# A change to a kernel

A Trainium2 kernel in raw Bass for eight cores. Each change is traced through the code before it is run; then its result is given, and at the end why.

## The inputs

The reference program's inputs, by name, type and shape, before any split over the cores:

~~~text
x: float32 [64, 64, 112, 112]
L0_conv_weight: float32 [64, 64]
L0_conv_bias: float32 [64]
L0_conv_offsets: int32 [64, 2]
L1_conv_weights: float32 [64, 8]
~~~

## The kernel

This version passes the check below.

~~~python
from contextlib import ExitStack
import concourse.bass as bass
from concourse import mybir
import numpy as np
CORES = 8
P = 128
C = 64
BATCH, H, W = 64, 112, 112
IMAGES = BATCH // CORES
HALVES = P // C
HALF_ROWS = H // HALVES
HALF = HALF_ROWS * W
IMAGE = C * H * W
SHARE = IMAGES * IMAGE
NORM_GROUPS = 32
MEMBERS = P // NORM_GROUPS
PAD = 3
HALO = -(-(PAD * W + PAD) // 64) * 64
BANK = 512
PIECE = 4 * W
PIECES = HALF // PIECE
GROUP_PIECES = 2
GROUP = GROUP_PIECES * PIECE
GROUPS = HALF // GROUP
CHUNK_GROUPS = ((0, 2), (2, 4), (4, 6), (6, 7))
CHUNKS = len(CHUNK_GROUPS)
IMAGE_BUFS = 5
SHIFT_BUFS = 2
SLOTS = 3
LAYER1_AFTER = [(0,) * GROUPS, (0, 0, 0, 0, 2, 1, 1)] + [(0, 0, 1, 2, 2, 1, 1)] * (IMAGES - 3) \
    + [(0, 0, 1, 0, 0, 2, 0)]
STATS_PIECES = [(0, 0, 0, 1, 2, 2, 2), (2, 4, 1, 2, 5, 0, 0)] + [(1, 0, 2, 5, 6, 0, 0)] * (IMAGES - 3) + [(0,) * GROUPS]
PIECES_BETWEEN = (1, 2)
LAYER1_BETWEEN = 2
LAST_STATS_AFTER, LAST_ROOT_AFTER = 2, 3
EPS = 1e-5
assert HALF % GROUP == 0 and PIECE <= BANK and all(sum(pieces) == PIECES for pieces in STATS_PIECES[1:-1])
assert IMAGES * IMAGE + 2 * HALO < 1 << 24
TAPS = 8
TAP_STRIDE = TAPS // 2
TAP_COLUMNS = P + (TAPS - 1) * HALVES
IDENTITY, SAME_GROUP, FIRST_TAP = 0, P, 2 * P
PARITY = FIRST_TAP + TAP_COLUMNS
ROW_LIMIT = PARITY + HALVES
SIGNS = ROW_LIMIT + HALVES
W0_ROW = SIGNS + MEMBERS - 1
W1_ROW = W0_ROW + C
BIAS = W1_ROW + TAPS
PARAMETERS = BIAS + 1
def chunk_of(g):
    return next(j for j, (first, end) in enumerate(CHUNK_GROUPS) if first <= g < end)
def chunk_span(j):
    first, end = CHUNK_GROUPS[j]
    return slice(first * GROUP, end * GROUP)
def build(nc, x, offsets, parameters, out):
    f32, i32 = mybir.dt.float32, mybir.dt.int32
    ALU, ACT, AX = mybir.AluOpType, mybir.ActivationFunctionType, mybir.AxisListType.X
    x_images = x[HALO:HALO + SHARE].rearrange("(n p f) -> n p f", n=IMAGES, p=P)
    x_elements = x.rearrange("(n o) -> n o", o=1)
    out_images = out.rearrange("b c h w -> (b c h w)").rearrange("(n p f) -> n p f", n=IMAGES, p=P)
    with ExitStack() as ctx:
        def sb(name, shape, dt=f32):
            return ctx.enter_context(nc.sbuf_tensor(name, shape, dt))
        def sem(name):
            return ctx.enter_context(nc.semaphore(name))
        images = [sb(f"images{b}", [P, HALF]) for b in range(IMAGE_BUFS)]
        shifted = [sb(f"shifted{s}", [P, HALF]) for s in range(SHIFT_BUFS)]
        square_out = sb("square_out", [P, GROUP])
        params = sb("params", [P, PARAMETERS])
        group_mean = sb("group_mean", [P, P])
        group_share = sb("group_share", [P, P])
        w0_blocks = sb("w0_blocks", [P, P])
        w1_diagonals = sb("w1_diagonals", [P, TAPS, P])
        w1_blocks = sb("w1_blocks", [P, P])
        w0_scaled = sb("w0_scaled", [P, 2, P])
        w1_scaled = sb("w1_scaled", [P, 2, P])
        bias0 = sb("bias0", [P, 2, 1])
        bias1 = sb("bias1", [P, 2, 1])
        shift_guess = sb("shift_guess", [P, 2, 1])
        group_bias = sb("group_bias", [P, 1])
        bn = sb("bn", [P, PIECES, 6])
        moments = sb("moments", [P, MEMBERS + 1])
        x1_sums = sb("x1_sums", [P, 2, 2, GROUPS])
        x1_totals = sb("x1_totals", [P, 2])
        x_stats_g = sb("x_stats_g", [P, 2, MEMBERS + 1])
        x1_stats_g = sb("x1_stats_g", [P, 2])
        small = sb("small", [P, 2, 6])
        offs = sb("offs", [P, 2], i32)
        offs_f = sb("offs_f", [P, 2])
        flat_shift = sb("flat_shift", [P, 2])
        start = sb("start", [P, GROUPS], i32)
        index = sb("index", [P, IMAGES, GROUPS], i32)
        col_mask = sb("col_mask", [P, 2, PAD], i32)
        row_mask = sb("row_mask", [P, 2, PAD], i32)
        slots = [ctx.enter_context(nc.psum_tensor(f"slot{s}", [P, GROUP_PIECES, BANK], f32)) for s in range(SLOTS)]
        stats_ps = ctx.enter_context(nc.psum_tensor("stats_ps", [P, BANK], f32))
        mean_ps = ctx.enter_context(nc.psum_tensor("mean_ps", [P, BANK], f32))
        params_loaded, offsets_loaded = sem("params_loaded"), sem("offsets_loaded")
        matrices_ready, w1_spread, w1_placed = sem("matrices_ready"), sem("w1_spread"), sem("w1_placed")
        w1_taken = sem("w1_taken")
        starts_ready, index_ready = sem("starts_ready"), sem("index_ready")
        x_loaded = [[sem(f"x_loaded{b}_{j}") for j in range(CHUNKS)] for b in range(IMAGE_BUFS)]
        stored = [[sem(f"stored{b}_{j}") for j in range(CHUNKS)] for b in range(IMAGE_BUFS)]
        gathered = [[sem(f"gathered{s}_{j}") for j in range(CHUNKS)] for s in range(SHIFT_BUFS)]
        edges_fixed = sem("edges_fixed")
        l0_filled, l1_filled = sem("l0_filled"), sem("l1_filled")
        l0_added, l1_evacuated = sem("l0_added"), sem("l1_evacuated")
        squares_summed = sem("squares_summed")
        moments_ready, stats_ready = sem("moments_ready"), sem("stats_ready")
        variance_ready, root_ready = sem("variance_ready"), sem("root_ready")
        weights_ready, mean_ready, bias_ready = sem("weights_ready"), sem("mean_ready"), sem("bias_ready")
        masks_ready = sem("masks_ready")
        dve_step = sem("dve_step")
        identity = params[:, IDENTITY:IDENTITY + P]
        same_group = params[:, SAME_GROUP:SAME_GROUP + P]
        def column(at):
            return params[:, at:at + 1]
        bias_in = column(BIAS)
        def image(n):
            return images[n % IMAGE_BUFS]
        def image_uses(n):
            return n // IMAGE_BUFS + 1
        def shift_buf(n):
            return shifted[n % SHIFT_BUFS]
        def group(t, g):
            return t[:, g * GROUP:(g + 1) * GROUP].rearrange("p (b c) -> p b c", b=GROUP_PIECES)
        def products_in(slot):
            return slots[slot][:, :, 0:PIECE]
        chains = [("x", 0), ("x1", 0), ("x", 1)]
        for n in range(2, IMAGES):
            chains += [("x", n), ("x1", n - 1)]
        chains.append(("x1", IMAGES - 1))
        def x_chain(n):
            return chains.index(("x", n))
        def x1_chain(n):
            return chains.index(("x1", n))
        TOTAL = IMAGES * GROUPS
        following = {}
        order, done = [], 0
        for n in range(IMAGES):
            for g in range(GROUPS):
                count = LAYER1_AFTER[n][g]
                following[n, g] = range(done, done + count)
                order += [(0, n * GROUPS + g)] + [(1, t) for t in following[n, g]]
                done += count
            if n == 0:
                between = range(LAYER1_BETWEEN)
                order += [(1, t) for t in between]
                done = LAYER1_BETWEEN
        rest = range(done, TOTAL)
        order += [(1, t) for t in rest]
        place = {item: k for k, item in enumerate(order)}
        def slot_of(layer, t):
            return place[layer, t] % SLOTS
        block = ctx.enter_context(nc.Block())
        @block.sync
        def _(sp):
            def load(n):
                for j in range(CHUNKS):
                    if n >= IMAGE_BUFS:
                        sp.wait_ge(stored[n % IMAGE_BUFS][j], 16 * image_uses(n - IMAGE_BUFS))
                    sp.dma_start(image(n)[:, chunk_span(j)], x_images[n, :, chunk_span(j)]) \
                        .then_inc(x_loaded[n % IMAGE_BUFS][j], 16)
            def store(n):
                for j, (first, end) in enumerate(CHUNK_GROUPS):
                    sp.wait_ge(l1_evacuated, n * GROUPS + end)
                    sp.dma_start(out_images[n, :, chunk_span(j)], image(n)[:, chunk_span(j)]) \
                        .then_inc(stored[n % IMAGE_BUFS][j], 16)
            sp.dma_start(offs[:], offsets[:, :]).then_inc(offsets_loaded, 16)
            sp.dma_start(params[:], parameters[:, :]).then_inc(params_loaded, 16)
            for n in range(IMAGES):
                if n > 0:
                    sp.wait_ge(gathered[(n - 1) % SHIFT_BUFS][0], 16 * ((n - 1) // SHIFT_BUFS + 1))
                load(n)
                if n + 1 >= IMAGE_BUFS and n + 1 < IMAGES:
                    store(n + 1 - IMAGE_BUFS)
            sp.wait_ge(gathered[(IMAGES - 1) % SHIFT_BUFS][CHUNKS // 2 - 1], 16 * ((IMAGES - 1) // SHIFT_BUFS + 1))
            for n in range(IMAGES - IMAGE_BUFS, IMAGES):
                store(n)
            for b in range(IMAGE_BUFS):
                for j in range(CHUNKS):
                    sp.wait_ge(stored[b][j], 16 * len(range(b, IMAGES, IMAGE_BUFS)))
        @block.gpsimd
        def _(pool):
            nc.gpsimd.iota(start[:], [[GROUP, GROUPS]], base=HALO, channel_multiplier=HALF).then_inc(starts_ready, 1)
            pool.wait_ge(params_loaded, 16)
            for j in range(TAPS):
                nc.gpsimd.tensor_scalar(w1_diagonals[:, j, :], identity, column(W1_ROW + j), None, ALU.mult) \
                    .then_inc(w1_spread, 1)
            for n in range(IMAGES):
                pool.wait_ge(index_ready, n + 1)
                if n > 0:
                    pool.wait_ge(x_loaded[n % IMAGE_BUFS][0], 16 * image_uses(n))
                for j, (first, end) in enumerate(CHUNK_GROUPS):
                    if n >= SHIFT_BUFS:
                        pool.wait_ge(l0_filled, (n - SHIFT_BUFS) * GROUPS + end)
                    nc.gpsimd.indirect_dma_start(
                        shift_buf(n)[:, chunk_span(j)], None, x_elements,
                        bass.IndirectOffsetOnAxis(ap=index[:, n, first:first + 1], axis=0)) \
                        .then_inc(gathered[n % SHIFT_BUFS][j], 16)
        @block.scalar
        def _(act):
            def square(n, g):
                t = n * GROUPS + g
                act.wait_ge(l0_added, t + 1)
                if t > 0:
                    act.wait_ge(squares_summed, t)
                nc.scalar.activation(group(square_out, 0), group(image(n), g), ACT.Square,
                                     bias=shift_guess[:, n % 2, :],
                                     accum_out=x1_sums[:, n % 2, 1, g:g + 1]).then_inc(squares_summed, 1)
            def layer1(t):
                n, g = divmod(t, GROUPS)
                if g == 0:
                    act.wait_ge(bias_ready, x1_chain(n) + 1)
                act.wait_ge(l1_filled, t + 1)
                nc.scalar.activation(group(image(n), g), products_in(slot_of(1, t)), ACT.Identity,
                                     bias=bias1[:, n % 2, :]).then_inc(l1_evacuated, 1)
            def root(number, layer):
                act.wait_ge(variance_ready, number + 1)
                nc.scalar.activation(small[:, layer, 2:3], small[:, layer, 1:2], ACT.Sqrt).then_inc(root_ready, 1)
            act.wait_ge(w1_placed, 1)
            nc.scalar.activation(w1_blocks[:], mean_ps[:, 0:P], ACT.Identity).then_inc(w1_taken, 1)
            root(0, 0)
            for n in range(IMAGES):
                for g in range(GROUPS):
                    if g == 2 and n > 1:
                        root(x1_chain(n - 1), 1)
                    if g == GROUPS - 1 and 0 < n < IMAGES - 1:
                        root(x_chain(n + 1), 0)
                    if g > 0:
                        square(n, g - 1)
                    elif n > 1:
                        square(n - 1, GROUPS - 1)
                    for t in following[n, g]:
                        layer1(t)
                if n == 0:
                    square(0, GROUPS - 1)
                    root(x1_chain(0), 1)
                    for t in between:
                        if t == 0:
                            root(x_chain(1), 0)
                        layer1(t)
            square(IMAGES - 1, GROUPS - 1)
            for t in rest:
                if t == rest[0] + LAST_ROOT_AFTER:
                    root(x1_chain(IMAGES - 1), 1)
                layer1(t)
        @block.vector
        def _(dve):
            steps = 0
            def then(ins):
                nonlocal steps
                steps += 1
                ins.then_inc(dve_step, 1)
                dve.wait_ge(dve_step, steps)
            V = nc.vector
            dve.wait_ge(offsets_loaded, 16)
            then(V.tensor_copy(offs_f[:], offs[:]))
            then(V.scalar_tensor_tensor(flat_shift[:, 0:1], offs_f[:, 0:1], float(W), offs_f[:, 1:2],
                                        ALU.mult, ALU.add))
            dve.wait_ge(starts_ready, 1)
            for n in range(IMAGES):
                V.tensor_scalar(index[:, n, :], start[:], flat_shift[:, 0:1], float(n * IMAGE), ALU.add, ALU.add) \
                    .then_inc(index_ready, 1)
            dve.wait_ge(params_loaded, 16)
            for k in range(PAD):
                V.tensor_scalar(row_mask[:, 0, k:k + 1], offs_f[:, 0:1], float(k), column(ROW_LIMIT),
                                ALU.add, ALU.is_lt)
                V.tensor_scalar(row_mask[:, 1, k:k + 1], offs_f[:, 0:1], float(k), column(ROW_LIMIT + 1),
                                ALU.add, ALU.is_gt)
                V.tensor_scalar(col_mask[:, 0, k:k + 1], offs_f[:, 1:2], float(k), 0.0, ALU.add, ALU.is_lt)
                last = V.tensor_scalar(col_mask[:, 1, k:k + 1], offs_f[:, 1:2], float(k), float(PAD - 1),
                                       ALU.add, ALU.is_gt)
            then(last)
            V.tensor_scalar(group_mean[:], same_group, 1 / MEMBERS, None, ALU.mult)
            V.tensor_scalar(group_share[:], same_group, 1 / (MEMBERS * HALF), None, ALU.mult).then_inc(matrices_ready, 1)
            by_half = w0_blocks[:].rearrange("p (o h) -> p h o", h=HALVES)
            for h in range(HALVES):
                ins = V.tensor_scalar(by_half[:, h, :], params[:, W0_ROW:W0_ROW + C], column(PARITY + h), None, ALU.mult)
            then(ins)
            def x_stats(n, k):
                first = k * PIECE // GROUP
                if k * PIECE == chunk_span(chunk_of(first)).start:
                    dve.wait_ge(x_loaded[n % IMAGE_BUFS][chunk_of(first)], 16 * image_uses(n))
                return V.bn_stats(bn[:, k, :], image(n)[:, k * PIECE:(k + 1) * PIECE])
            def x_moments():
                then(V.bn_aggr(moments[:, 0:2], bn[:].rearrange("p k s -> p (k s)")))
                V.tensor_scalar(moments[:, 2:MEMBERS + 1], params[:, SIGNS:SIGNS + MEMBERS - 1], moments[:, 0:1], None,
                                ALU.mult).then_inc(moments_ready, 1)
            def x_variance(n):
                s, stats = small[:, 0, :], x_stats_g[:, n % 2, :]
                dve.wait_ge(stats_ready, x_chain(n) + 1)
                then(V.tensor_copy(stats, stats_ps[:, 0:MEMBERS + 1]))
                V.scalar_tensor_tensor(shift_guess[:, n % 2, :], stats[:, 0:1], -1.0, group_bias[:],
                                       ALU.mult, ALU.subtract)
                contrasts = stats[:, 2:MEMBERS + 1]
                then(V.scalar_tensor_tensor(s[:, 3:MEMBERS + 2], contrasts, 1.0, contrasts, ALU.mult, ALU.mult,
                                            accum_out=s[:, 0:1]))
                V.tensor_scalar(s[:, 1:2], s[:, 0:1], stats[:, 1:2], EPS, ALU.add, ALU.add) \
                    .then_inc(variance_ready, 1)
            def x1_moments(n):
                dve.wait_ge(squares_summed, (n + 1) * GROUPS)
                V.reduce_sum(x1_totals[:], x1_sums[:, n % 2, :, :], AX).then_inc(moments_ready, 1)
            def x1_variance(n):
                s = small[:, 1, :]
                dve.wait_ge(stats_ready, x1_chain(n) + 1)
                then(V.tensor_copy(x1_stats_g[:], stats_ps[:, 0:2]))
                then(V.tensor_tensor(s[:, 0:1], x1_stats_g[:, 0:1], shift_guess[:, n % 2, :], ALU.add))
                then(V.scalar_tensor_tensor(s[:, 4:5], s[:, 0:1], s[:, 0:1], x1_stats_g[:, 1:2],
                                            ALU.mult, ALU.subtract))
                V.tensor_scalar(s[:, 1:2], s[:, 4:5], -1.0, EPS, ALU.mult, ALU.add).then_inc(variance_ready, 1)
            def weights(number, layer, n):
                s = small[:, layer, :]
                dve.wait_ge(root_ready, number + 1)
                then(V.reciprocal(s[:, 0:1], s[:, 2:3]))
                then(V.scalar_tensor_tensor(s[:, 3:4], s[:, 0:1], s[:, 1:2], s[:, 0:1], ALU.mult, ALU.mult))
                then(V.tensor_scalar(s[:, 4:5], s[:, 3:4], -0.5, 1.5, ALU.mult, ALU.add))
                if layer == 0:
                    V.tensor_scalar(w0_scaled[:, n % 2, :], w0_blocks[:], s[:, 0:1], s[:, 4:5], ALU.mult, ALU.mult) \
                        .then_inc(weights_ready, 1)
                else:
                    then(V.tensor_tensor(s[:, 3:4], s[:, 0:1], s[:, 4:5], ALU.mult))
                    V.scalar_tensor_tensor(w1_scaled[:, n % 2, :], w1_blocks[:], s[:, 3:4], identity,
                                           ALU.mult, ALU.add).then_inc(weights_ready, 1)
            def bias(number, layer, n):
                dve.wait_ge(mean_ready, number + 1)
                if layer == 0:
                    ins = V.tensor_tensor(bias0[:, n % 2, :], bias_in, mean_ps[:, 0:1], ALU.subtract)
                else:
                    ins = V.tensor_tensor(bias1[:, n % 2, :], x1_stats_g[:, 0:1], mean_ps[:, 0:1], ALU.subtract)
                ins.then_inc(bias_ready, 1)
                if layer == 0:
                    dve.wait_ge(bias_ready, number + 1)
            def edge(n, j):
                dve.wait_ge(gathered[n % SHIFT_BUFS][j], 16 * (n // SHIFT_BUFS + 1))
                mean = x_stats_g[:, n % 2, 0:1].unsqueeze(2)
                here = chunk_span(j)
                rows = (here.stop - here.start) // W
                for side, at in ((0, 0), (1, HALF - PAD * W)):
                    if here.start <= at < here.stop:
                        outer = shift_buf(n)[:, at:at + PAD * W].rearrange("p (h w) -> p h w", w=W)
                        then(V.copy_predicated(outer, row_mask[:, side, :].unsqueeze(2).to_broadcast([P, PAD, W]),
                                               mean.to_broadcast([P, PAD, W])))
                columns = bass.AP(tensor=shift_buf(n), offset=here.start,
                                  ap=[[HALF, P], [W, rows], [W - PAD, 2], [1, PAD]])
                V.copy_predicated(
                    columns, col_mask[:].unsqueeze(1).to_broadcast([P, rows, 2, PAD]),
                    mean.unsqueeze(3).to_broadcast([P, rows, 2, PAD])).then_inc(edges_fixed, 1)
            def layer0(n, g):
                t = n * GROUPS + g
                dve.wait_ge(l0_filled, t + 1)
                V.scalar_tensor_tensor(group(image(n), g), products_in(slot_of(0, t)), bias0[:, n % 2, :],
                                       group(image(n), g), ALU.add, ALU.add,
                                       accum_out=x1_sums[:, n % 2, 0, g:g + 1]).then_inc(l0_added, 1)
            for k in range(PIECES):
                ins = x_stats(0, k)
            then(ins)
            x_moments()
            dve.wait_ge(stats_ready, 1)
            then(V.tensor_copy(group_bias[:], stats_ps[:, MEMBERS + 1:MEMBERS + 2]))
            x_variance(0)
            weights(0, 0, 0)
            edge(0, 0)
            bias(0, 0, 0)
            def next_pieces(n, first, end):
                for k in range(first, end):
                    ins = x_stats(n, k)
                    if k == PIECES - 1:
                        then(ins)
                        x_moments()
            for n in range(IMAGES):
                has_next = n + 1 < IMAGES
                taken = 0
                for g in range(GROUPS):
                    if g == GROUPS - 1 and n > 0 and has_next:
                        x_variance(n + 1)
                        edge(n + 1, 0)
                        weights(x_chain(n + 1), 0, n + 1)
                    layer0(n, g)
                    if g + 2 < GROUPS and g + 2 == CHUNK_GROUPS[chunk_of(g + 2)][0]:
                        edge(n, chunk_of(g + 2))
                    if n > 1:
                        if g == 0:
                            x1_moments(n - 1)
                        if g == 1:
                            x1_variance(n - 1)
                        if g == 2:
                            weights(x1_chain(n - 1), 1, n - 1)
                        if g == 3:
                            bias(x1_chain(n - 1), 1, n - 1)
                    if has_next:
                        next_pieces(n + 1, taken, taken + STATS_PIECES[n][g])
                        taken += STATS_PIECES[n][g]
                        if g == GROUPS - 1 and n > 0:
                            bias(x_chain(n + 1), 0, n + 1)
                if n == 0:
                    x1_moments(0)
                    next_pieces(1, taken, taken + PIECES_BETWEEN[0])
                    taken += PIECES_BETWEEN[0]
                    x1_variance(0)
                    next_pieces(1, taken, taken + PIECES_BETWEEN[1])
                    taken += PIECES_BETWEEN[1]
                    dve.wait_ge(w1_taken, 1)
                    weights(x1_chain(0), 1, 0)
                    bias(x1_chain(0), 1, 0)
                    next_pieces(1, taken, PIECES)
                    x_variance(1)
                    edge(1, 0)
                    weights(x_chain(1), 0, 1)
                    bias(x_chain(1), 0, 1)
            x1_moments(IMAGES - 1)
            x1_variance(IMAGES - 1)
            weights(x1_chain(IMAGES - 1), 1, IMAGES - 1)
            bias(x1_chain(IMAGES - 1), 1, IMAGES - 1)
        @block.tensor
        def _(pe):
            def products(weight, source, g, slot):
                from_, into = group(source, g), products_in(slot)
                for k in range(GROUP_PIECES):
                    ins = nc.tensor.matmul(into[:, k, :], weight, from_[:, k, :], start=True, stop=True)
                return ins
            def slot_free(layer, t):
                before = place[layer, t] - SLOTS
                if before >= 0:
                    used_by, number = order[before]
                    pe.wait_ge(l1_evacuated if used_by else l0_added, number + 1)
            def layer0(n, g):
                t = n * GROUPS + g
                if g == 0:
                    pe.wait_ge(weights_ready, x_chain(n) + 1)
                if g == CHUNK_GROUPS[chunk_of(g)][0]:
                    pe.wait_ge(edges_fixed, n * CHUNKS + chunk_of(g) + 1)
                slot_free(0, t)
                products(w0_scaled[:, n % 2, :], shift_buf(n), g, slot_of(0, t)).then_inc(l0_filled, 1)
            def layer1(t):
                n, g = divmod(t, GROUPS)
                if g == 0:
                    pe.wait_ge(weights_ready, x1_chain(n) + 1)
                slot_free(1, t)
                products(w1_scaled[:, n % 2, :], image(n), g, slot_of(1, t)).then_inc(l1_filled, 1)
            def x_group_stats(number):
                pe.wait_ge(moments_ready, number + 1)
                if number > 0:
                    pe.wait_ge(bias_ready, number)
                nc.tensor.matmul(stats_ps[:, 0:MEMBERS + 1], group_mean[:], moments[:], start=True, stop=True) \
                    .then_inc(stats_ready, 1)
            def x1_group_stats(number):
                pe.wait_ge(moments_ready, number + 1)
                pe.wait_ge(bias_ready, number)
                nc.tensor.matmul(stats_ps[:, 0:2], group_share[:], x1_totals[:],
                                 start=True, stop=True).then_inc(stats_ready, 1)
            def mean_product(number, layer, n):
                pe.wait_ge(weights_ready, number + 1)
                weight, mean = ((w0_scaled[:, n % 2, :], x_stats_g[:, n % 2, 0:1]),
                                (w1_scaled[:, n % 2, :], x1_stats_g[:, 0:1]))[layer]
                nc.tensor.matmul(mean_ps[:, 0:1], weight, mean, start=True, stop=True).then_inc(mean_ready, 1)
            pe.wait_ge(matrices_ready, 1)
            pe.wait_ge(params_loaded, 16)
            nc.tensor.matmul(stats_ps[:, MEMBERS + 1:MEMBERS + 2], group_mean[:], bias_in, start=True, stop=True)
            pe.wait_ge(w1_spread, TAPS)
            for j in range(TAPS):
                at = FIRST_TAP + (TAPS - 1 - j) * HALVES
                ins = nc.tensor.matmul(mean_ps[:, 0:P], params[:, at:at + P], w1_diagonals[:, j, :],
                                       start=j == 0, stop=j == TAPS - 1)
            ins.then_inc(w1_placed, 1)
            x_group_stats(0)
            pe.wait_ge(w1_taken, 1)
            mean_product(0, 0, 0)
            for n in range(IMAGES):
                for g in range(GROUPS):
                    layer0(n, g)
                    if n > 1:
                        if g == 1:
                            x1_group_stats(x1_chain(n - 1))
                        if g == 3:
                            mean_product(x1_chain(n - 1), 1, n - 1)
                    for t in following[n, g]:
                        layer1(t)
                    if 0 < n < IMAGES - 1 and g == GROUPS - 1:
                        mean_product(x_chain(n + 1), 0, n + 1)
                    if 0 < n < IMAGES - 1 and g == GROUPS - 2:
                        x_group_stats(x_chain(n + 1))
                if n == 0:
                    x1_group_stats(x1_chain(0))
                    mean_product(x1_chain(0), 1, 0)
                    for t in between:
                        layer1(t)
                        if t == 0:
                            x_group_stats(x_chain(1))
                    mean_product(x_chain(1), 0, 1)
            last = x1_chain(IMAGES - 1)
            for t in rest:
                layer1(t)
                if t == rest[0] + LAST_STATS_AFTER:
                    x1_group_stats(last)
                if t == TOTAL - GROUPS:
                    mean_product(last, 1, IMAGES - 1)
def _constants():
    partition = np.arange(P)
    half, member = partition % HALVES, partition % MEMBERS
    same_group = np.kron(np.eye(NORM_GROUPS), np.ones((MEMBERS, MEMBERS)))
    first_tap = (partition // HALVES * TAP_STRIDE * HALVES + half)[:, None]
    taps = (np.arange(TAP_COLUMNS)[None, :] - (TAPS - 1) * HALVES - first_tap) % P == 0
    parity = np.stack([half == 0, half == 1], axis=1)
    far = 4 * H
    limits = np.stack([np.where(half == 0, 0, -far), np.where(half == 1, PAD - 1, far)], axis=1)
    signs = np.array([[1, 1, -1, -1], [1, -1, 1, -1], [1, -1, -1, 1]])[:, member].T
    return np.concatenate([np.eye(P), same_group, taps, parity, limits, signs], axis=1).astype(np.float32)
def kernel(**inputs):
    import concourse.bacc as bacc
    from concourse.bass_utils import run_bass_kernel_spmd
    nc = bacc.Bacc("TRN2", target_bir_lowering=False, num_devices=CORES)
    w0, w1, b0, offsets = (np.repeat(np.asarray(inputs[name]), HALVES, axis=0) for name in
                           ("L0_conv_weight", "L1_conv_weights", "L0_conv_bias", "L0_conv_offsets"))
    shared = {"in_offsets": offsets,
              "in_parameters": np.concatenate([_constants(), w0, w1, b0[:, None]], axis=1)}
    x = np.ascontiguousarray(inputs["x"]).reshape(-1)
    around = np.zeros(HALO, x.dtype)
    x = np.concatenate([around, x, around])
    per_core = [{"in_x": x[c * SHARE:(c + 1) * SHARE + 2 * HALO], **shared}
                for c in range(CORES)]
    args = [nc.dram_tensor(name, a.shape, mybir.dt.from_np(a.dtype), kind="ExternalInput").ap()
            for name, a in per_core[0].items()]
    out = nc.dram_tensor("out", (IMAGES, C, H, W), mybir.dt.float32, kind="ExternalOutput").ap()
    build(nc, *args, out)
    results = run_bass_kernel_spmd(nc, per_core, core_ids=list(range(CORES))).results
    return np.concatenate([r["out"] for r in results])
~~~

## The check

Each version is built for the chip and then run in the instruction-level simulator with its race detector on. The run must end, and the outputs must be finite and agree with the reference within bounds. A version can fail by a data race, a semaphore race, a deadlock, NaN or inf, wrong values, a read of memory that it has not written, or a refusal by the build. The simulator fills memory that was never written with NaN and refuses most reads of bytes that still belong to an earlier tile.

## Change 1, to the kernel above

~~~diff
--- before.py
+++ after.py
@@ -111,6 +111,7 @@
         weights_ready, mean_ready, bias_ready = sem("weights_ready"), sem("mean_ready"), sem("bias_ready")
         masks_ready = sem("masks_ready")
         dve_step = sem("dve_step")
+        halves_summed = sem("halves_summed")
         identity = params[:, IDENTITY:IDENTITY + P]
         same_group = params[:, SAME_GROUP:SAME_GROUP + P]
         def column(at):
@@ -414,10 +415,22 @@
             bias(x1_chain(IMAGES - 1), 1, IMAGES - 1)
         @block.tensor
         def _(pe):
+            opened = 0
             def products(weight, source, g, slot):
                 from_, into = group(source, g), products_in(slot)
-                for k in range(GROUP_PIECES):
-                    ins = nc.tensor.matmul(into[:, k, :], weight, from_[:, k, :], start=True, stop=True)
+                first, second = slice(0, P // 2), slice(P // 2, P)
+                nonlocal opened
+                for rows, k in ((first, 0), (second, 1)):
+                    for columns in (first, second):
+                        ins = nc.tensor.matmul(into[columns, k, :], weight[rows, columns], from_[rows, k, :],
+                                               start=True, stop=False)
+                opened += 1
+                ins.then_inc(halves_summed, 1)
+                pe.wait_ge(halves_summed, opened)
+                for rows, k in ((first, 1), (second, 0)):
+                    for columns in (first, second):
+                        ins = nc.tensor.matmul(into[columns, k, :], weight[rows, columns], from_[rows, k, :],
+                                               start=False, stop=True)
                 return ins
             def slot_free(layer, t):
                 before = place[layer, t] - SLOTS
~~~

### Trace

**Step 1. The diff, hunk by hunk.**
- Hunk 1 adds a semaphore, `halves_summed`, beside `dve_step`.
- Hunk 2 adds a counter, `opened = 0`, in the PE block.
- Hunk 2 also rewrites `products`. Two matmuls of 128 rows by 128 columns become eight of 64 by 64. Four carry `start=True, stop=False`, then comes an increment and a wait, and four carry `start=False, stop=True`. It touches the slot banks, `weight` (`w0_scaled` or `w1_scaled`), `source` (`shifted` or `images`), and through the callers `l0_filled` and `l1_filled`.

**Step 2. The new semaphore.** Singles in the code come to 23, `x_loaded` and `stored` are 5·4 = 20 each, and `gathered` is 2·4 = 8. That makes 71, and 72 with the new one, well under the 256 of the core. Only the PE increments it, by 1 per call, and only the PE waits on it.

First call: `opened` becomes 1, `ins.then_inc(halves_summed, 1)` gives 1, and the wait asks for 1. Call 57 waits for 57. The last is call 2·8·7 = 112, and it waits for 112. Nothing clears it, and the increment for a wait always comes earlier on the same queue. Increment 58 cannot be issued before wait 57 is met, so no other increment can meet a wait early. There is no deadlock on the PE's own queue.

**Step 3. The Python scope.** `nonlocal opened` stands after `first, second = ...` but before any use of `opened`, and `opened = 0` is bound in `_(pe)`, the enclosing function. That is legal. `first` and `second` are locals of `products` and shadow nothing that `products` uses.

**Step 4. Shapes and operand legality.** `into = products_in(slot)` is [128, 2, 448]. `into[columns, k, :]` is 64 partitions by 448 fp32 = 1792 bytes, inside one 2 KiB bank. `weight[rows, columns]` is [64, 64], and `from_[rows, k, :]` is [64, 448]. Contraction rows match: partitions 0–63 or 64–127 on both operands. Output partitions match the column half: 64 weight columns go to 64 partitions.

Start partitions are 0 and 64, which are among the 0/32/64/96 that the Trainium skill (TensorE page) names for tile positions. The row comes from the inputs' start and the column from the output's start, and both agree here. No `tile_position` is passed; the printed lines do not show how the builder derives it, and the starts give it no ambiguity.

**Step 5. Do two row tiles meet in one bank within a phase?** Each slot is [P, 2, 512] fp32, two banks; call those of slot 0 b0 and b1. Phase 1 order for call 1:
- rows 0–63, columns 0–63, b0
- rows 0–63, columns 64–127, b0
- rows 64–127, columns 0–63, b1
- rows 64–127, columns 64–127, b1

The upper row tile writes only b0 and the lower only b1. The two matmuls that share a bank share a row tile and differ in column tile, so they name disjoint partitions. Phase 2 uses `((first, 1), (second, 0))`: the upper writes b1, the lower b0. Again there is one row tile per bank.

**Step 6. Do row tiles meet across the phase boundary?** The Trainium skill (PSUM page) warns that writes from different row tiles into one bank × quadrant collide, so queue order alone is not enough. Here phase 2's first matmul writes b1 with the upper tile, after phase 1 wrote b1 with the lower tile. The increment hangs on phase 1's last matmul, an engine instruction, so it fires on completion. The TensorE page states that matmuls end in program order, so that completion covers all four. `pe.wait_ge(halves_summed, opened)` stands before phase 2. Closed.

**Step 7. Do row tiles meet across calls?** Call 1 ends with the lower tile in b0 of slot 0. Call 2 begins with the upper tile in a bank of another slot, because `slot_of` is `place % 3` and consecutive places use different slots. PE also runs full-height matmuls into `stats_ps` and `mean_ps`, which are separate banks: 3·2 + 2 = 8 banks in all.

Reuse of slot 0 at place 3: `slot_free` waits for `l0_added` or `l1_evacuated` of place 0. That engine waited for `l0_filled` or `l1_filled`, which the last phase 2 matmul of place 0 raised. So the old lower-tile write is over before the new upper-tile write. A middle place such as 40 waits on place 37 alike, and the last place, 111, on 108.

**Step 8. Do the accumulation bits survive?** `start=True` on columns 0–63 of b0 clears quadrants 0 and 1 of b0. The next, on columns 64–127, clears quadrants 2 and 3. Zero regions are per bank × quadrant, so the second does not wipe the first. The b1 pair is likewise separate. Phase 2 has no `start` and names exactly the same 64 partitions and 448 columns, so every bit is set and it adds. Between phases no other matmul enters the bank. Bits from an earlier use of the slot are cleared by the new `start=True`. No address is accumulated without a first write.

**Step 9. Values.** For b0, output columns c get W[0:64, c]ᵀ·x[0:64] in phase 1 and W[64:128, c]ᵀ·x[64:128] in phase 2, both from piece 0. For b1 the row halves come in the other order, both from piece 1. Each sum is the full contraction over 128; only the fp32 addition order differs.

**Step 10. Do the completion signals still cover everything?** `products` returns the last phase 2 matmul, and the callers attach `l0_filled` or `l1_filled`. Consumers are DVE `layer0`, ACT `layer1`, and Pool's gather, which reuses `shifted` after `l0_filled`. The earlier matmuls end before the last one, as the TensorE page says of packed tiles, where a single increment on the last is sound. ACT's overwrite of `image(n)` after `l1_filled` is therefore ordered behind every read of it.

Two increments never land on one instruction: `halves_summed` sits on the fourth matmul and the caller's on the eighth. The mid-call wait cannot close a cycle, since it depends on PE work already issued.

**Step 11. Reads of unwritten bytes.** The union of the eight operands is exactly the old operands' bytes. The waits on `weights_ready`, `edges_fixed` and `slot_free` still precede the call.

**Step 12. Weighing.** No step left a fault. The riskiest new access is the upper row tile's write to bank k=1 right after the lower tile wrote it, and `pe.wait_ge(halves_summed, opened)` closes it. What remains is how the builder takes 64 × 64 fp32 tiles, which no printed line shows. The forecast is that this version would pass.

Verdict before the run: it passes the check (chance of passing: 85 in 100).

### Result

The version passed the check. It also gave the right result on a Trainium2 chip.

## Why change 1 passed

A near version failed with a data race:

~~~text
PsumBankConflict: PSUM bank conflict (core 0): PE WRITE(slot0) and the earlier PE WRITE(slot0) both use PSUM bank 1, partitions 0-31, and nothing orders them: the earlier instruction is PE instruction #14 and engine PE is only synchronized with PE instructions through #10. PSUM collision: two Tensor Engine matmuls from different row tiles (stationary operands at SBUF partitions 64 and 0, tiling mode 64x64) write the same PSUM bank quadrant (partitions 0-63 and 0-63) without ordering. The PE array runs different row tiles of one tiling mode concurrently; on trn2 this is NRT error 1004 (PSUM_COLLISION) at 4 or more fp32 columns per matmul and silently wrong sums at 1-2 columns.
[cut]
~~~

From that version to this one:

~~~diff
--- before.py
+++ after.py
@@ -112,4 +112,5 @@
         masks_ready = sem("masks_ready")
         dve_step = sem("dve_step")
+        halves_summed = sem("halves_summed")
         identity = params[:, IDENTITY:IDENTITY + P]
         same_group = params[:, SAME_GROUP:SAME_GROUP + P]
@@ -415,11 +416,20 @@
         @block.tensor
         def _(pe):
+            opened = 0
             def products(weight, source, g, slot):
                 from_, into = group(source, g), products_in(slot)
                 first, second = slice(0, P // 2), slice(P // 2, P)
-                for rows, k, opens in ((first, 0, True), (second, 1, True), (first, 1, False), (second, 0, False)):
+                nonlocal opened
+                for rows, k in ((first, 0), (second, 1)):
                     for columns in (first, second):
                         ins = nc.tensor.matmul(into[columns, k, :], weight[rows, columns], from_[rows, k, :],
-                                               start=opens, stop=not opens)
+                                               start=True, stop=False)
+                opened += 1
+                ins.then_inc(halves_summed, 1)
+                pe.wait_ge(halves_summed, opened)
+                for rows, k in ((first, 1), (second, 0)):
+                    for columns in (first, second):
+                        ins = nc.tensor.matmul(into[columns, k, :], weight[rows, columns], from_[rows, k, :],
+                                               start=False, stop=True)
                 return ins
             def slot_free(layer, t):
~~~

Each call writes both banks of a slot with two row tiles. In the first phase the rows 0–63 tile writes k = 0 and the rows 64–127 tile writes k = 1. In the second phase they swap banks. The swap is where it could have broken: the PE array runs different row tiles concurrently, so queue order does not separate them. The message states that rule, and the PSUM page of the Trainium skill leaves the synchronisation to software.

The line that holds is `pe.wait_ge(halves_summed, opened)`, with `ins.then_inc(halves_summed, 1)` on the last matmul of the first phase. The increment fires on that matmul's completion, and matmuls end in program order, so all four writes are over before the swap.

The near version ran the same four (rows, k) pairs in one loop with no wait. Its run reports two PE writes to `slot0`, bank 1, partitions 0-31, with stationary operands at partitions 64 and 0, and PE synchronised only through #10 while the earlier write is #14. The pair is likely `(second, 1)` followed by `(first, 1)`, both for the first column half.

Across calls, consecutive places use different slots, and `slot_free` waits for the slot's reader. The second phase, with `start=False`, adds to exactly the columns and quadrants that the first phase opened.

The trace in hindsight. Step 6 decided it: it asked whether the two row tiles meet in a bank across the phase boundary, and closed that with the increment on the fourth matmul and the wait before the fifth. Its recounts hold: 23 + 20 + 20 + 8 = 71 semaphores before the change, 72 after; 2·8·7 = 112 calls; places 40 and 111 wait on 37 and 108.

The doubt left open in steps 4 and 12, how the builder takes 64 by 64 fp32 tiles without a `tile_position`, is settled: the build accepted them, the simulator's values agreed, and the chip gave the right result. The near version's message also names tiling mode 64x64.

To carry over. When a full-height matmul is split into row tiles of one tiling mode that accumulate into the same PSUM bank quadrant, check that a wait on the first tile's completion or an explicit drain stands before the other tile's write, because TensorE queue order alone does not order different row tiles of one tiling mode.
